# A change to a kernel

A Trainium2 kernel in Tile. Each change is traced through the code before it is run; then its result is given, and at the end why.

## The reference

~~~python
import numpy as np
import jax
import jax.numpy as jnp
def _softmax(x, axis=-1):
    return jax.nn.softmax(x, axis=axis)
def _gelu(x):
    return jax.nn.gelu(x, approximate=True)
def _silu(x):
    return jax.nn.silu(x)
def _sigmoid(x):
    return jax.nn.sigmoid(x)
def _layernorm(x, axis=-1, eps=1e-05):
    m = jnp.mean(x, axis=axis, keepdims=True)
    v = jnp.var(x, axis=axis, keepdims=True)
    return (x - m) / jnp.sqrt(v + eps)
def _scatter_add(tgt, idx, src, axis=0):
    return tgt.at[idx].add(src)
def _segment_sum(src, seg, n):
    return jax.ops.segment_sum(src, seg, n)
kernel_name = 'mk_adaln_d1_jaxref_r8_563a82'
def setup_inputs(seed: int=0):
    np.random.seed(seed)
    _w = jnp.asarray
    def _L0_attn_setup():
        import jax, jax.numpy as jnp
        import numpy as np
        D_HEAD = 64
        MASK_FILL = -1000000.0
        key = jax.random.key(seed)
        ks = jax.random.split(key, 5)
        batch, seq, d_model, n_heads, d_head = (4, 256, 128, 16, D_HEAD)
        bound_qkv = float(np.sqrt(6.0 / (d_model + n_heads * d_head)))
        bound_out = float(np.sqrt(6.0 / (d_head + n_heads * d_model)))
        return {'resid': jax.random.normal(ks[0], (batch, seq, d_model), dtype=jnp.float32), 'W_Q': jax.random.uniform(ks[1], (d_model, n_heads, d_head), jnp.float32, -bound_qkv, bound_qkv), 'W_K': jax.random.uniform(ks[2], (d_model, n_heads, d_head), jnp.float32, -bound_qkv, bound_qkv), 'W_V': jax.random.uniform(ks[3], (d_model, n_heads, d_head), jnp.float32, -bound_qkv, bound_qkv), 'W_out': jax.random.uniform(ks[4], (d_head, n_heads, d_model), jnp.float32, -bound_out, bound_out), 'b_out': jnp.zeros((d_model,), dtype=jnp.float32)}
    _L0_attn_in = _L0_attn_setup()
    def _L0_ffn_setup():
        import jax, jax.numpy as jnp
        import numpy as np
        from jax import lax
        D = 128
        H = 512
        E = 8
        TOPK = 2
        key = jax.random.key(seed)
        ks = jax.random.split(key, 7)
        s = 0.02
        return {'x': jax.random.normal(ks[0], (2, 256, D), dtype=jnp.float32), 'W1': jax.random.normal(ks[1], (E, D, H), dtype=jnp.float32) * s, 'b1': jnp.zeros((E, H), dtype=jnp.float32), 'W2': jax.random.normal(ks[2], (E, H, D), dtype=jnp.float32) * s, 'b2': jnp.zeros((E, D), dtype=jnp.float32), 'Wr': jax.random.normal(ks[3], (D, E), dtype=jnp.float32) * s, 'br': jnp.zeros((E,), dtype=jnp.float32)}
    _L0_ffn_in = _L0_ffn_setup()
    _L0_c = _w((lambda *s: np.random.randn(*s).astype(np.float32) * 0.05)(16, 128))
    _L0_wmod = _w((lambda *s: np.random.randn(*s).astype(np.float32) * 0.05)(128, 6 * 128) * 128 ** (-0.5))
    _d = {'L0_attn_resid': _L0_attn_in['resid'], 'L0_attn_W_Q': _L0_attn_in['W_Q'], 'L0_attn_W_K': _L0_attn_in['W_K'], 'L0_attn_W_V': _L0_attn_in['W_V'], 'L0_attn_W_out': _L0_attn_in['W_out'], 'L0_attn_b_out': _L0_attn_in['b_out'], 'L0_ffn_W1': _L0_ffn_in['W1'], 'L0_ffn_b1': _L0_ffn_in['b1'], 'L0_ffn_W2': _L0_ffn_in['W2'], 'L0_ffn_b2': _L0_ffn_in['b2'], 'L0_ffn_Wr': _L0_ffn_in['Wr'], 'L0_ffn_br': _L0_ffn_in['br'], 'L0_c': _L0_c, 'L0_wmod': _L0_wmod}
    _x0 = _d['L0_attn_resid']
    _d['L0_attn_resid'] = jax.random.normal(jax.random.fold_in(jax.random.key(seed), 1), (16, 512, 128), dtype=_x0.dtype)
    del _x0
    return _d
def reference(L0_attn_resid, L0_attn_W_Q, L0_attn_W_K, L0_attn_W_V, L0_attn_W_out, L0_attn_b_out, L0_ffn_W1, L0_ffn_b1, L0_ffn_W2, L0_ffn_b2, L0_ffn_Wr, L0_ffn_br, L0_c, L0_wmod):
    def _L0_attn_ref(resid, W_Q, W_K, W_V, W_out, b_out):
        import jax, jax.numpy as jnp
        import numpy as np
        D_HEAD = 64
        MASK_FILL = -1000000.0
        seq = resid.shape[1]
        d_head = W_Q.shape[-1]
        q = jnp.einsum('bsd,dhk->bshk', resid, W_Q)
        k = jnp.einsum('bsd,dhk->bshk', resid, W_K)
        v = jnp.einsum('bsd,dhk->bshk', resid, W_V)
        scores = jnp.einsum('bqhk,bkhd->bhqd', q, k.astype(q.dtype)) if False else jnp.einsum('bqhc,bshc->bhqs', q, k)
        scores = scores / jnp.sqrt(jnp.asarray(d_head, dtype=scores.dtype))
        causal_mask = jnp.triu(jnp.ones((seq, seq), dtype=bool), k=1)
        scores = jnp.where(causal_mask, MASK_FILL, scores)
        probs = jax.nn.softmax(scores, axis=-1)
        z = jnp.einsum('bhqs,bshc->bqhc', probs, v)
        out = jnp.einsum('bqhc,chd->bqd', z, W_out) + b_out
        return out
    def _L0_ffn_ref(x, W1, b1, W2, b2, Wr, br):
        import jax, jax.numpy as jnp
        import numpy as np
        from jax import lax
        D = 128
        H = 512
        E = 8
        TOPK = 2
        B, S, _ = x.shape
        xf = x.reshape(-1, D)
        logits = xf @ Wr + br
        topv, _ = lax.top_k(logits, TOPK)
        thresh = topv[:, TOPK - 1:TOPK]
        masked = jnp.where(logits >= thresh, logits, -jnp.inf)
        weights = jax.nn.softmax(masked, axis=-1)
        h = jax.nn.gelu(jnp.einsum('td,edh->eth', xf, W1) + b1[:, None, :], approximate=False)
        expert_out = jnp.einsum('eth,ehd->etd', h, W2) + b2[:, None, :]
        out = jnp.einsum('etd,te->td', expert_out, weights)
        return out.reshape(B, S, D)
    x = L0_attn_resid
    mod = (_silu(L0_c) @ L0_wmod).reshape(L0_c.shape[0], 6, 1, -1)
    sa, ca, ga, sb, cb, gb = (mod[:, 0], mod[:, 1], mod[:, 2], mod[:, 3], mod[:, 4], mod[:, 5])
    ga = (2 * (ga >= 0) - 1) * jnp.maximum(jnp.abs(ga), 0.25)
    gb = (2 * (gb >= 0) - 1) * jnp.maximum(jnp.abs(gb), 0.25)
    h = _layernorm(x, axis=-1) * (1 + ca) + sa
    x = x + ga * _L0_attn_ref(h, L0_attn_W_Q, L0_attn_W_K, L0_attn_W_V, L0_attn_W_out, L0_attn_b_out)
    h = _layernorm(x, axis=-1) * (1 + cb) + sb
    x = x + gb * _L0_ffn_ref(h, L0_ffn_W1, L0_ffn_b1, L0_ffn_W2, L0_ffn_b2, L0_ffn_Wr, L0_ffn_br)
    return x
_drawn_inputs = setup_inputs
def setup_inputs(seed=0):
    import zlib
    import numpy as np
    out = dict(_drawn_inputs(seed))
    spreads = {'L0_attn_b_out': (0.0, 0.338),
     'L0_ffn_b1': (0.0, 0.8),
     'L0_ffn_b2': (0.0, 0.487),
     'L0_ffn_br': (0.0, 0.46)}
    factors = {'L0_attn_W_Q': 8.0,
     'L0_attn_W_K': 8.0,
     'L0_attn_W_V': 4.134,
     'L0_attn_W_out': 4.081,
     'L0_ffn_W1': 5.97,
     'L0_ffn_W2': 5.39,
     'L0_ffn_Wr': 3.655}
    for name, (base, spread) in spreads.items():
        noise = np.random.default_rng([zlib.crc32(name.encode()), seed]).standard_normal(out[name].shape)
        drawn = base * np.exp(spread * noise) if base else spread * noise
        out[name] = jnp.asarray(drawn.astype(out[name].dtype))
    for name, factor in factors.items():
        out[name] = (out[name] * factor).astype(out[name].dtype)
    return out
~~~

## The kernel

This version passes the check below. Parts that the changes do not touch are left out, as marked.

~~~python
from contextlib import ExitStack
import concourse.bass as bass
import concourse.tile as tile
from concourse import mybir
from concourse._compat import with_exitstack
from concourse.bass import ts
from concourse.masks import make_causal_mask, make_identity
FP = mybir.dt.float32
I32 = mybir.dt.int32
AF = mybir.ActivationFunctionType
ALU = mybir.AluOpType
AX = mybir.AxisListType
P = 128
EPS = 1e-5
MASKED = -1e30
@with_exitstack
def kernel_body(
    ctx: ExitStack,
    tc: tile.TileContext,
    resid: bass.AP,
    w_q: bass.AP,
    w_k: bass.AP,
# ... lines 23 to 34 left out
):
    nc = tc.nc
    B, S, D = resid.shape
    NH, DH = w_q.shape[1:]
    E, _, HID = w1.shape
    assert D == P and 2 * DH == P and S == 512 and NH == 16 and E == 8
    NT = S // P
    NP = NH // 2
    VH = 2 if NH * DH > 512 else 1
    VW = NH * DH // VH
    NHC = HID // P
    DENSE = B - 1
    GROUPS = [list(range(0, B // 2)), list(range(B // 2, DENSE))]
    GROUP_OF = {b: g for g, members in enumerate(GROUPS) for b in members}
    TT = 256
    C = TT // P
    GT = [len(members) * NT for members in GROUPS]
    NST = [2 * n * P // TT + E - 1 for n in GT]
    ROWW = HID + NHC * D + D + NHC
    QSCALE = 1.0 / float(DH) ** 0.5
    const = ctx.enter_context(tc.tile_pool(name="const", bufs=1))
    work = ctx.enter_context(tc.tile_pool(name="work", bufs=2))
    small = ctx.enter_context(tc.tile_pool(name="small", bufs=3))
    ring = ctx.enter_context(tc.tile_pool(name="ring", bufs=4, space=bass.MemoryType.PSUM))
    def banks(name):
        return ring.tile([P, 2, 512], FP, tag="ring", name=name)
    def bank(name):
        return banks(name)[:, 0, :]
    rt = ctx.enter_context(tc.tile_pool(name="rt", bufs=1))
    dram = ctx.enter_context(tc.tile_pool(name="dram", bufs=1, space=bass.MemoryType.DRAM))
    ET = mybir.EngineType
    in_order = tc.manual_schedule(engines={ET.PE, ET.DVE, ET.Activation, ET.SP})
    in_order.__enter__()
    class Pinned:
        last, free = None, []
        def behind(self, ins, others):
            for other in others:
                tc.add_manual_dep(
                    ins,
                    other.name,
                    mybir.DependencyInfo(mybir.DependencyClass.NoSync, mybir.DependencyReason.DATA),
                    reason="program order",
                )
        def call(self, name, free, *args, **kw):
            made = getattr(nc.gpsimd, name)(*args, **kw)
            self.behind(made.ins, [self.last] if self.last else [])
            if free:
                self.free.append(made.ins)
            else:
                self.behind(made.ins, self.free)
                self.last, self.free = made.ins, []
            return made
        def __getattr__(self, name):
            return lambda *args, **kw: self.call(name, False, *args, **kw)
    gpsimd = Pinned()
    c_sb = const.tile([B, D], FP, name="c_sb")
    nc.sync.dma_start(out=c_sb, in_=c)
    x_tiles = {}
    def load_x(b):
        x = work.tile([P, NT, D], FP, tag="x", name=f"x_{b}", bufs=3)
        nc.sync.dma_start(out=x, in_=resid[b].rearrange("(t p) d -> p t d", p=P))
        x_tiles[b] = x
    load_x(0)
    wmod_sb = work.tile([P, 6, D], FP, tag="pT", name="wmod_sb")
    nc.scalar.dma_start(out=wmod_sb, in_=wmod.rearrange("k (j d) -> k j d", d=D))
    wq_sb = const.tile([P, NH * DH], FP, name="wq_sb")
    nc.scalar.dma_start(out=wq_sb, in_=w_q.rearrange("d h k -> d (h k)"))
    wk_sb = const.tile([P, NH * DH], FP, name="wk_sb")
    nc.sync.dma_start(out=wk_sb, in_=w_k.rearrange("d h k -> d (h k)"))
    wv_sb = const.tile([P, NH * DH], FP, name="wv_sb")
    nc.scalar.dma_start(out=wv_sb, in_=w_v.rearrange("d h k -> d (h k)"))
    load_x(1)
    wo_sb = const.tile([P, NP, D], FP, name="wo_sb")
# ... lines 108 to 110 left out
    bo_sb = const.tile([P, D], FP, name="bo_sb")
    nc.gpsimd.dma_start(out=bo_sb, in_=b_out.partition_broadcast(P))
    br_sb = const.tile([P, E], FP, name="br_sb")
    nc.gpsimd.dma_start(out=br_sb, in_=b_r.partition_broadcast(P))
    wr_sb = const.tile([P, E], FP, name="wr_sb")
    nc.gpsimd.dma_start(out=wr_sb, in_=w_r)
    b1_sb = const.tile([E * NHC, P], FP, name="b1_sb")
    nc.gpsimd.dma_start(out=b1_sb, in_=b1.rearrange("e (k p) -> (e k) p", p=P))
    ident = const.tile([P, P], FP, name="ident")
    make_identity(nc, ident)
    mask = const.tile([P, S], FP, name="mask")
    nc.gpsimd.memset(mask, 0.0)
    make_causal_mask(nc, mask[:, S - P : S], MASKED)
    half = const.tile([P, NT], FP, name="half")
    nc.gpsimd.memset(half, -0.5)
    sg = const.tile([B, D], FP, name="sg")
# ... lines 127 to 132 left out
    scT = const.tile([P, B], FP, name="scT")
# ... lines 134 to 137 left out
    modT = const.tile([P, 2, B], FP, name="modT")
# ... lines 139 to 143 left out
    graw = const.tile([B, 2 * D], FP, name="graw")
    nc.vector.tensor_copy(graw, ps[:B, : 2 * D])
    gneg = work.tile([B, 2 * D], FP, tag="o", name="gneg")
    nc.vector.tensor_scalar_mul(gneg, graw, -1.0)
    gate = const.tile([B, 2 * D], FP, name="gate")
# ... lines 149 to 155 left out
    shift_scale = const.tile([B, 2 * D], FP, name="shift_scale")
    nc.vector.tensor_copy(shift_scale, ps[:B, : 2 * D])
    nc.vector.tensor_scalar_add(shift_scale[:, D:], shift_scale[:, D:], 1.0)
    def gate_rows(b, k, name):
        ps = bank(f"ps_{name}_{b}")
        nc.tensor.matmul(ps[:, :D], ident[:B, b : b + 1].to_broadcast([B, P]), gate[:, k * D : (k + 1) * D], start=True, stop=True)
        g = small.tile([P, D], FP, tag="gate", name=f"{name}_{b}", bufs=2)
        nc.vector.tensor_copy(g, ps[:, :D])
        return g
    ps = bank("ps_b1")
    nc.tensor.transpose(ps[:, : E * NHC], b1_sb, ident[: E * NHC, : E * NHC])
    b1T = const.tile([P, E * NHC], FP, name="b1T")
    nc.vector.tensor_copy(b1T, ps[:, : E * NHC])
    wall = dram.tile([E * P, ROWW], FP, name="wall")
    zero = const.tile([P, 2 * D], FP, name="zero")
    nc.gpsimd.memset(zero, 0.0)
    hs = [dram.tile([NST[g] * TT, D], FP, name=f"hs_{g}") for g in range(len(GROUPS))]
    ys = [dram.tile([NST[g] * TT, D], FP, name=f"ys_{g}") for g in range(len(GROUPS))]
    def lay_out():
        nc.sync.dma_start(out=wall[:, :HID], in_=w1.rearrange("e d h -> (e d) h"))
        for k in range(NHC):
            nc.sync.dma_start(
                out=wall[:, HID + k * D : HID + (k + 1) * D].rearrange("(e p) d -> e p d", p=P),
                in_=w2[:, k * P : (k + 1) * P, :],
            )
        nc.sync.dma_start(
            out=wall[:, HID + NHC * D : HID + NHC * D + D].rearrange("(e p) d -> e p d", p=P),
            in_=b2.unsqueeze(1).to_broadcast([E, P, D]),
        )
        nc.sync.dma_start(
            out=wall[:, ROWW - NHC :].rearrange("(e p) k -> p e k", p=P),
            in_=b1T.rearrange("p (e k) -> p e k", k=NHC),
        )
        for g in range(len(GROUPS)):
            nc.sync.dma_start(
                out=hs[g].rearrange("(s p c) d -> p s (c d)", p=P, c=C),
                in_=zero.unsqueeze(1).to_broadcast([P, NST[g], 2 * D]),
            )
    after = const.tile([P, P], FP, name="after")
# ... lines 195 to 199 left out
    ones = const.tile([P, P], FP, name="ones")
    nc.gpsimd.memset(ones, 1.0)
    full_tiles = [n * P // TT for n in GT]
    tile_rows = const.tile([P, max(full_tiles)], FP, name="tile_rows")
    nc.gpsimd.iota(tile_rows, pattern=[[TT, max(full_tiles)]], base=0, channel_multiplier=0,
                   allow_small_or_imprecise_dtypes=True)
    slot_no = const.tile([P, max(NST)], FP, name="slot_no")
    nc.gpsimd.iota(slot_no, pattern=[[1, max(NST)]], base=0, channel_multiplier=0,
                   allow_small_or_imprecise_dtypes=True)
    part_no = const.tile([P, 1], FP, name="part_no")
# ... lines 210 to 213 left out
    def layernorm(b, which):
        x = x_tiles[b]
        n = f"{b}_{which}"
        st = small.tile([P, NT, nc.vector.BN_STATS_DIM], FP, tag="st", name=f"st_{n}", bufs=2)
        mv = small.tile([P, NT, nc.vector.BN_AGGR_DIM], FP, tag="mv", name=f"mv_{n}", bufs=2)
        for t in range(NT):
            nc.vector.bn_stats(out=st[:, t, :], in_=x[:, t, :])
            nc.vector.bn_aggr(out=mv[:, t, :], in_=st[:, t, :])
        rstd = small.tile([P, NT], FP, tag="rstd", name=f"rstd_{n}", bufs=2)
        nc.vector.tensor_scalar_add(rstd, mv[:, :, 1], EPS)
        gpsimd.tensor_tensor(rstd, rstd, half, ALU.pow)
        xn = work.tile([P, NT, D], FP, tag="xn", name=f"xn_{n}")
        xn_tiles[b, which] = (xn, mv, rstd)
    def normalise(b, which):
        xn, mv, rstd = xn_tiles[b, which]
        for t in range(NT):
            nc.vector.tensor_scalar(
                xn[:, t, :], x_tiles[b][:, t, :], mv[:, t, 0:1], rstd[:, t : t + 1], ALU.subtract, ALU.mult
            )
    def transposed(b, hT):
        xn, _, _ = xn_tiles.pop((b, 0))
        ps = bank(f"ps_hT_{b}")
        for t in range(NT):
            nc.tensor.transpose(ps[:, ts(t, P)], xn[:, t, :], ident)
        nc.scalar.activation(
            hT, ps, AF.Identity, bias=modT[:, 0, b : b + 1], scale=modT[:, 1, b : b + 1]
        )
    row_tiles = {}
    def modulation_rows(b):
        ps = bank(f"ps_row_{b}")
        nc.tensor.matmul(ps[:, : 2 * D], ident[:B, b : b + 1].to_broadcast([B, P]), shift_scale, start=True, stop=True)
        row = small.tile([P, 2 * D], FP, tag="row", name=f"row_{b}", bufs=2)
        row_tiles[b] = row
        evictions.append(lambda: nc.scalar.copy(row, ps[:, : 2 * D]))
    h2 = {}
    h2_rows = {b: dram.tile([S, D], FP, name=f"h2_rows_{b}") for b in range(B)}
    x_rows = {b: dram.tile([S, D], FP, name=f"x_rows_{b}") for b in range(DENSE)}
    def in_rows(a):
        return a.rearrange("(t p) d -> p t d", p=P)
    def second_norm(b):
        x = x_tiles[b]
        _, mv, rstd = xn_tiles[b, 1]
        xn, _, _ = xn_tiles.pop((b, 1))
        row = row_tiles.pop(b)
        off = small.tile([P, NT], FP, tag="off", name=f"off_{b}", bufs=2)
        nc.vector.scalar_tensor_tensor(off, mv[:, :, 0], -1.0, rstd, ALU.mult, ALU.mult)
        for t in range(NT):
            gpsimd.tensor_scalar(
                xn[:, t, :], x[:, t, :], rstd[:, t : t + 1], off[:, t : t + 1], ALU.mult, ALU.add
            )
        full = [P, NT, D]
        gpsimd.tensor_tensor(xn, xn, row[:, D:].unsqueeze(1).to_broadcast(full), ALU.mult)
        gpsimd.tensor_tensor(xn, xn, row[:, :D].unsqueeze(1).to_broadcast(full), ALU.add)
        h2[b] = xn
        if b != DENSE:
            nc.sync.dma_start(out=in_rows(x_rows[b]), in_=x)
        nc.sync.dma_start(out=in_rows(h2_rows[b]), in_=xn)
# ... lines 271 to 276 left out
    def project_qk(b, n):
        ps = banks(f"ps_qk_{b}_{n}")
        nc.tensor.matmul(ps[:, 0, :], wq_sb[:, ts(n, P)], hT1[b], start=True, stop=True)
        nc.tensor.matmul(ps[:, 1, :], wk_sb[:, ts(n, P)], hT1[b], start=True, stop=True)
        qk = work.tile([P, 2, S], FP, tag="qk", name=f"qk_{b}_{n}")
        qk_tiles[b, n] = qk
        evictions.append(lambda: nc.scalar.copy(qk, ps))
    def project_v(b, vh, half_of):
        if half_of == 0:
            v_tiles[b, vh] = work.tile([P, NT, VW], FP, tag="v", name=f"v_{b}_{vh}")
        v = v_tiles[b, vh]
        ps = banks(f"ps_v_{b}_{vh}_{half_of}")
        for k in range(2):
            t = 2 * half_of + k
            nc.tensor.matmul(ps[:, k, :], hT1[b][:, ts(t, P)], wv_sb[:, ts(vh, VW)], start=True, stop=True)
        evictions.append(lambda: nc.scalar.copy(v[:, 2 * half_of : 2 * half_of + 2, :], ps))
    def evict():
        while evictions:
            evictions.pop(0)()
    def scores(b, n, tiles):
        qk = qk_tiles[b, n]
        ps = banks(f"sc_{b}_{n}_{tiles[0]}")
        at = {}
# ... lines 300 to 309 left out
        p = work.tile([P, 2, off], FP, tag=f"p_{tiles[0]}", name=f"p_{b}_{n}_{tiles[0]}")
        den = small.tile([P, len(tiles), 2], FP, tag=f"den_{tiles[0]}", name=f"den_{b}_{n}_{tiles[0]}")
# ... lines 312 to 314 left out
    def masked_max(b, n, tiles, got):
        ps, p, _, at = got
        nmax = small.tile([P, len(tiles), 2], FP, tag=f"nmax_{tiles[0]}", name=f"nmax_{b}_{n}_{tiles[0]}")
# ... lines 318 to 331 left out
        return nmax
    def exps(tiles, got, nmax):
        _, p, den, at = got
        for k, i in enumerate(tiles):
            for j in range(2):
                r = slice(at[i], at[i] + (i + 1) * P)
                nc.scalar.activation(
                    p[:, j, r], p[:, j, r], AF.Exp, bias=nmax[:, k, j : j + 1], scale=-1.0,
                    accum_out=den[:, k, j : j + 1],
                )
    def divide(b, n, tiles, got):
        _, p, den, at = got
        rden = small.tile([P, len(tiles), 2], FP, tag=f"rden_{tiles[0]}", name=f"rden_{b}_{n}_{tiles[0]}")
        nc.vector.reciprocal(rden, den)
        for k, i in enumerate(tiles):
            for j in range(2):
                r = slice(at[i], at[i] + (i + 1) * P)
                gpsimd.tensor_scalar(p[:, j, r], p[:, j, r], rden[:, k, j : j + 1], 1.0, ALU.mult, ALU.mult)
    def transposes(b, n, tiles):
        if tiles[0] == 0:
            pT_tiles[b, n] = work.tile([P, 2, NT, S], FP, tag="pT", name=f"pT_{b}_{n}")
        pT = pT_tiles[b, n]
# ... lines 354 to 365 left out
        def copy():
            for i, off in copies:
                nc.vector.tensor_copy(
                    pT[:, :, : i + 1, ts(i, P)],
                    ps[:, :, off : off + (i + 1) * P].rearrange("p j (t q) -> p j t q", q=P),
                )
        return copy
    def z(b, n):
        v, pT = v_tiles[b, n // (NP // VH)], pT_tiles.pop((b, n))
# ... lines 375 to 385 left out
        zT = work.tile([P, S], FP, tag="zT", name=f"zT_{b}_{n}", bufs=NP + 2)
        nc.scalar.copy(zT, ps)
        zT_tiles[b, n] = zT
    def attend(cur, prev, nxt, first=(), middle=(), last=()):
        if cur:
            a = scores(*cur, (0, 1))
            c = scores(*cur, (2,))
            a_max = masked_max(*cur, (0, 1), a)
            exps((0, 1), a, a_max)
            c_max = masked_max(*cur, (2,), c)
            exps((2,), c, c_max)
        for task in first:
            task()
        if prev:
            copy = transposes(*prev, (3,))
        if nxt:
            project_qk(*nxt)
        if prev:
            copy()
        if cur:
            divide(*cur, (0, 1), a)
            divide(*cur, (2,), c)
        evict()
        if cur:
            d = scores(*cur, (3,))
            d_max = masked_max(*cur, (3,), d)
            exps((3,), d, d_max)
        if prev:
            z(*prev)
        for task in middle:
            task()
        if cur:
            copy = transposes(*cur, (0, 1))
            divide(*cur, (3,), d)
            copy()
            transposes(*cur, (2,))()
        for task in last:
            task()
    hT2 = {}
    attn_out = {}
    def project_out(b, half_of):
        if half_of == 0:
            attn_out[b] = bank(f"ps_o_{b}")
        ps = attn_out[b]
        for t in range(2 * half_of, 2 * half_of + 2):
            for n in range(NP):
                nc.tensor.matmul(
                    ps[:, ts(t, D)],
                    zT_tiles[b, n][:, ts(t, P)],
                    wo_sb[:, n, :],
                    start=(n == 0),
                    stop=(n == NP - 1),
                )
    def attended(b):
        x = x_tiles[b]
        ga = gate_rows(b, 0, "ga")
        o = work.tile([P, NT, D], FP, tag="o", name=f"o_{b}")
        ps3 = attn_out.pop(b).rearrange("p (t d) -> p t d", d=D)
        nc.vector.tensor_tensor(o, ps3, bo_sb.unsqueeze(1).to_broadcast([P, NT, D]), ALU.add)
        gpsimd.tensor_tensor(o, o, ga.unsqueeze(1).to_broadcast([P, NT, D]), ALU.mult)
        gpsimd.tensor_tensor(x, x, o, ALU.add)
    logit_banks = {}
    def logits(b):
        ps = bank(f"ps_r_{b}")
        for t in range(NT):
            nc.tensor.matmul(ps[:, ts(t, E)], hT2[b][:, ts(t, P)], wr_sb, start=True, stop=True)
        logit_banks[b] = ps
    most = const.tile([P, 1], FP, name="most")
    nc.vector.memset(most, 0.0)
    class Group:
        def __init__(self, g, tiles):
            self.wt = rt.tile([P, tiles, E], FP, tag="wt", name=f"wt_{g}")
            self.sel = rt.tile([P, tiles, E], FP, tag="sel", name=f"sel_{g}")
            self.more = rt.tile([P, tiles, E], FP, tag=f"more_{g}", name=f"more_{g}")
    groups = {}
    dense_wt = const.tile([P, NT, E], FP, name="dense_wt")
    def weights(b):
        ps = logit_banks.pop(b)
        lg = small.tile([P, NT, E], FP, tag="lg", name=f"lg_{b}", bufs=2)
        top = small.tile([P, NT, 8], FP, tag="top", name=f"top_{b}", bufs=2)
        den = small.tile([P, NT], FP, tag="rd", name=f"rd_{b}", bufs=2)
# ... lines 467 to 487 left out
    def first_layer_norm(b):
        layernorm(b, 0)
    def first_hT(b):
        hT1[b] = work.tile([P, S], FP, tag="hT1", name=f"hT1_{b}")
        transposed(b, hT1[b])
    def second_hT(b):
        hT2[b] = work.tile([P, S], FP, tag="hT2", name=f"hT2_{b}", bufs=1)
        ps = bank(f"ps_hT2_{b}")
        for t in range(NT):
            nc.tensor.transpose(ps[:, ts(t, P)], h2[b][:, t, :], ident)
        evictions.append(lambda: nc.scalar.copy(hT2[b], ps))
    def starting(b):
        return [
            lambda: first_layer_norm(b),
            lambda: normalise(b, 0),
            lambda: first_hT(b),
            lambda: project_v(b, 0, 0),
            lambda: project_v(b, 0, 1),
        ]
    def finishing(b):
        return [
            lambda: project_out(b, 0),
            lambda: (project_out(b, 1), attended(b)),
            lambda: modulation_rows(b),
            lambda: layernorm(b, 1),
            lambda: second_norm(b),
            lambda: second_hT(b),
            lambda: logits(b),
            lambda: weights(b),
        ]
    def route(g):
        G, gt, nst = groups[g], GT[g], NST[g]
        wt, sel = G.wt, G.sel
        full = [P, gt, E]
        def tmp(name):
            return rt.tile([P, gt, E], FP, tag=name, name=f"{name}_{g}")
        nth, nth2 = tmp("nth"), tmp("nth2")
        src, dst = sel, nth
        for step in (1, 2, 4):
            nc.vector.tensor_copy(dst[:, :, :step], src[:, :, :step])
            nc.vector.tensor_tensor(dst[:, :, step:], src[:, :, step:], src[:, :, : E - step], ALU.add)
            src, dst = dst, (nth2 if dst is nth else nth)
        nth = src
        first, second = tmp("first"), tmp("second")
        nc.vector.scalar_tensor_tensor(first, nth, 1.0, sel, ALU.is_equal, ALU.mult)
        nc.vector.scalar_tensor_tensor(second, nth, 2.0, sel, ALU.is_equal, ALU.mult)
        nc.vector.scalar_tensor_tensor(G.more, nth, 2.0, wt, ALU.is_gt, ALU.mult)
        any_more = rt.tile([P, 1], FP, tag="any_more", name=f"any_more_{g}")
        nc.vector.tensor_reduce(any_more, G.more.rearrange("p t e -> p (t e)"), AX.X, ALU.max)
        nc.vector.tensor_max(most, most, any_more)
        two, pos = nth, dst
        nc.vector.tensor_tensor(two, first, second, ALU.add)
        flat = two.rearrange("p t e -> p (t e)")
        ps = banks(f"ps_count_{g}")
        ps_before, ps_all = ps[:, 0, :], ps[:, 1, :]
        nc.tensor.matmul(ps_before[:, : gt * E], after, flat, start=True, stop=True)
        nc.tensor.matmul(ps_all[:, : gt * E], ones, flat, start=True, stop=True)
        yield
        carry = rt.tile([P, E, gt], FP, tag="carry", name=f"carry_{g}")
# ... lines 547 to 549 left out
        tot = rt.tile([P, E, gt], FP, tag="tot", name=f"tot_{g}")
        nc.vector.tensor_copy(tot, ps_all[:, : gt * E].rearrange("p (t e) -> p e t", e=E))
        upto = rt.tile([P, E, gt], FP, tag="upto", name=f"upto_{g}")
# ... lines 553 to 561 left out
        need = rt.tile([P, E, full_tiles[g]], FP, tag="need", name=f"need_{g}")
# ... lines 563 to 569 left out
        tiles_of = rt.tile([P, E], FP, tag="tiles_of", name=f"tiles_of_{g}")
        nc.vector.tensor_reduce(tiles_of, need, AX.X, ALU.add)
        end = rt.tile([P, E], FP, tag="end", name=f"end_{g}")
        nc.vector.tensor_tensor_scan(end, ones[:, :E], tiles_of, 0.0, ALU.mult, ALU.add)
        past = rt.tile([P, nst, E], FP, tag="past", name=f"past_{g}")
# ... lines 575 to 581 left out
        expert = rt.tile([P, nst], FP, tag="expert", name=f"expert_{g}")
        nc.vector.tensor_reduce(expert, past, AX.X, ALU.add)
        nc.vector.tensor_scalar(expert, expert, float(E - 1), float(P), ALU.min, ALU.mult)
        G.rows_of = rt.tile([P, nst], I32, tag=f"rows_of_{g}", name=f"rows_of_{g}")
        nc.vector.tensor_tensor(G.rows_of, expert, part_no.to_broadcast([P, nst]), ALU.add)
        yield
        start = rt.tile([P, E], FP, tag="start", name=f"start_{g}")
        nc.vector.tensor_tensor(start, end, tiles_of, ALU.subtract)
        nc.vector.tensor_scalar_mul(start, start, float(TT))
        nc.vector.tensor_tensor(upto, upto, tot, ALU.subtract)
        nc.vector.tensor_tensor(upto, upto, start.unsqueeze(2).to_broadcast([P, E, gt]), ALU.add)
        nc.vector.tensor_tensor(
# ... lines 594 to 598 left out
        G.slot = rt.tile([P, 2, gt], I32, tag="slot", name=f"slot_{g}", bufs=2)
        G.weight = rt.tile([P, 2, gt], FP, tag="weight", name=f"weight_{g}", bufs=2)
        slot = rt.tile([P, 2, gt], FP, tag="slotf", name=f"slotf_{g}")
        for r, chosen in enumerate((first, second)):
            nc.vector.tensor_tensor(two, pos, chosen, ALU.mult)
            nc.vector.tensor_reduce(slot[:, r, :], two, AX.X, ALU.add)
            nc.vector.tensor_tensor(two, wt, chosen, ALU.mult)
            nc.vector.tensor_reduce(G.weight[:, r, :], two, AX.X, ALU.add)
            if r == 0:
                yield
        nc.vector.tensor_copy(G.slot, slot)
    def scattering(g):
        G = groups[g]
        rows = {}
        def load(b):
            rows[b] = work.tile([P, NT, D], FP, tag="rows", name=f"rows_{b}")
            nc.sync.dma_start(out=rows[b], in_=in_rows(h2_rows[b]))
        def send(b, t, r):
            i = (b - GROUPS[g][0]) * NT + t
            ins = gpsimd.call(
                "indirect_dma_start",
                True,
                out=hs[g],
                out_offset=bass.IndirectOffsetOnAxis(ap=G.slot[:, r, i : i + 1], axis=0),
                in_=rows[b][:, t, :],
                in_offset=None,
            )
            tc.declare_no_dep(ins.ins, group=f"scatter_{g}", reason="rows of their own")
            tc.add_to_no_dep_group(f"scatter_{g}", ins.ins)
        load(GROUPS[g][0])
        for b in GROUPS[g]:
            for t in range(NT):
                for r in range(2):
                    if t == 1 and r == 1 and b + 1 in GROUPS[g]:
                        load(b + 1)
                    send(b, t, r)
                    yield
    def slot_weights(g, s):
        wts = work.tile([P, ROWW], FP, tag="wexp", name=f"wexp_{g}_{s}", bufs=3)
        gpsimd.indirect_dma_start(
            out=wts,
            out_offset=None,
            in_=wall,
            in_offset=bass.IndirectOffsetOnAxis(ap=groups[g].rows_of[:, s : s + 1], axis=0),
        )
        return wts
    def slot_load(g, s):
        h = work.tile([P, C, D], FP, tag="hrow", name=f"hrow_{g}_{s}", bufs=3)
        nc.sync.dma_start(out=h, in_=hs[g][s * TT : (s + 1) * TT, :].rearrange("(c p) d -> p c d", p=P))
        return h
    def slot_rows(g, s, h):
        ps = bank(f"ps_hs_{g}_{s}")
        for c in range(C):
            nc.tensor.transpose(ps[:, ts(c, P)], h[:, c, :], ident)
        hT = work.tile([P, TT], FP, tag="hsT", name=f"hsT_{g}_{s}", bufs=2)
        nc.vector.tensor_copy(hT, ps[:, :TT])
        return hT
    def slot_hidden(g, s, wts, hT):
        hid = work.tile([P, NHC, TT], FP, tag="qk", name=f"hid_{g}_{s}")
        ps = banks(f"ps_h_{g}_{s}")
        parts = [ps[:, k // 2, k % 2 * TT : (k % 2 + 1) * TT] for k in range(NHC)]
        for k in range(NHC):
            nc.tensor.matmul(parts[k], wts[:, ts(k, P)], hT, start=True, stop=True)
        for k in range(NHC):
            nc.scalar.activation(
                hid[:, k, :], parts[k], AF.Gelu, bias=wts[:, ROWW - NHC + k : ROWW - NHC + k + 1]
            )
        return hid
    def slot_out(g, s, wts, hid):
        ps = bank(f"ps_e_{g}_{s}")
        for c in range(C):
            for k in range(NHC):
                nc.tensor.matmul(
                    ps[:, ts(c, D)],
                    hid[:, k, ts(c, P)],
                    wts[:, HID + k * D : HID + (k + 1) * D],
                    start=(k == 0),
                    stop=(k == NHC - 1),
                )
        y = work.tile([P, C, D], FP, tag="yrow", name=f"yrow_{g}_{s}", bufs=2)
        nc.vector.tensor_tensor(
            y,
            ps[:, : C * D].rearrange("p (c d) -> p c d", d=D),
            wts[:, HID + NHC * D : HID + NHC * D + D].unsqueeze(1).to_broadcast([P, C, D]),
            ALU.add,
        )
        nc.sync.dma_start(out=ys[g][s * TT : (s + 1) * TT, :].rearrange("(c p) d -> p c d", p=P), in_=y)
    def slots(g):
        rows = {s: slot_load(g, s) for s in range(2)}
        wts = {s: slot_weights(g, s) for s in range(2)}
        hT = {0: slot_rows(g, 0, rows.pop(0))}
        hid = {}
        for s in range(NST[g] + 1):
            if s + 2 < NST[g]:
                rows[s + 2] = slot_load(g, s + 2)
            if s < NST[g]:
                hid[s] = slot_hidden(g, s, wts[s], hT.pop(s))
            if s + 1 < NST[g]:
                hT[s + 1] = slot_rows(g, s + 1, rows.pop(s + 1))
            if s > 0:
                slot_out(g, s - 1, wts.pop(s - 1), hid.pop(s - 1))
            if s + 2 < NST[g]:
                wts[s + 2] = slot_weights(g, s + 2)
            yield
    def combining(g):
        G = groups[g]
        for b in GROUPS[g]:
            x = work.tile([P, NT, D], FP, tag="x", name=f"x2_{b}", bufs=3)
            nc.sync.dma_start(out=x, in_=in_rows(x_rows[b]))
            got = work.tile([P, 2, NT, D], FP, tag="p_3", name=f"got_{b}")
            for t in range(NT):
                i = (b - GROUPS[g][0]) * NT + t
                for r in range(2):
                    gpsimd.indirect_dma_start(
                        out=got[:, r, t, :],
                        out_offset=None,
                        in_=ys[g],
                        in_offset=bass.IndirectOffsetOnAxis(ap=G.slot[:, r, i : i + 1], axis=0),
                    )
                    if (t, r) == (NT - 1, 1):
                        yield lambda b=b, x=x, got=got: combine(g, b, x, got)
                    else:
                        yield None
    def combine(g, b, x, got):
        G = groups[g]
        gb = gate_rows(b, 1, "gb")
        y = work.tile([P, NT, D], FP, tag="o", name=f"y_{b}")
        for t in range(NT):
            i = (b - GROUPS[g][0]) * NT + t
            nc.vector.tensor_scalar_mul(y[:, t, :], got[:, 0, t, :], G.weight[:, 0, i : i + 1])
            nc.vector.scalar_tensor_tensor(
                y[:, t, :], got[:, 1, t, :], G.weight[:, 1, i : i + 1], y[:, t, :], ALU.mult, ALU.add
            )
        nc.vector.tensor_tensor(y, y, gb.unsqueeze(1).to_broadcast([P, NT, D]), ALU.mult)
        nc.vector.tensor_tensor(y, y, x, ALU.add)
        nc.sync.dma_start(out=in_rows(out[b]), in_=y)
    def dense_load(e):
        wts = work.tile([P, ROWW], FP, tag="wexp", name=f"dense_w_{e}", bufs=3)
        nc.sync.dma_start(out=wts, in_=wall[e * P : (e + 1) * P, :])
        return wts
    def dense_hidden(e, wts, hT):
        hid = work.tile([P, NHC, S], FP, tag="v", name=f"dense_hid_{e}")
        for k in range(0, NHC, 2):
            ps = banks(f"ps_dh_{e}_{k}")
            for j in range(2):
                nc.tensor.matmul(ps[:, j, :], wts[:, ts(k + j, P)], hT, start=True, stop=True)
            for j in range(2):
                at = ROWW - NHC + k + j
                nc.scalar.activation(hid[:, k + j, :], ps[:, j, :], AF.Gelu, bias=wts[:, at : at + 1])
        return hid
    def dense_out(e, wts, hid, wt, y):
# ... lines 750 to 759 left out
        o = work.tile([P, NT, D], FP, tag="rows", name=f"dense_o_{e}")
# ... lines 761 to 771 left out
    def dense(b, hT, x, wt):
        gb = gate_rows(b, 1, "gb")
        y = work.tile([P, NT, D], FP, tag="o", name=f"dense_y_{b}")
        nc.vector.memset(y, 0.0)
        wts = {e: dense_load(e) for e in range(2)}
        hid = {}
        for e in range(E + 1):
            if e < E:
                hid[e] = dense_hidden(e, wts[e], hT)
            if e > 0:
                dense_out(e - 1, wts.pop(e - 1), hid.pop(e - 1), wt, y)
            if e + 2 < E:
                wts[e + 2] = dense_load(e + 2)
            yield
        nc.vector.tensor_tensor(y, y, gb.unsqueeze(1).to_broadcast([P, NT, D]), ALU.mult)
        nc.vector.tensor_tensor(y, y, x, ALU.add)
        nc.sync.dma_start(out=in_rows(out[b]), in_=y)
    def dense_rest(b):
        h = work.tile([P, NT, D], FP, tag="xn", name=f"rest_h_{b}")
        nc.sync.dma_start(out=h, in_=in_rows(h2_rows[b]))
        x = work.tile([P, NT, D], FP, tag="x", name=f"rest_x_{b}", bufs=3)
        nc.sync.dma_start(out=x, in_=in_rows(out[b]))
        hT = work.tile([P, S], FP, tag="hT2", name=f"rest_hT_{b}", bufs=1)
# ... lines 795 to 799 left out
        at = (b - GROUPS[g][0]) * NT
        for _ in dense(b, hT, x, groups[g].more[:, at : at + NT, :]):
            pass
    def take(tasks, n):
        for _ in range(n):
            if next(tasks, tasks) is tasks:
                return
# ... lines 807 to 810 left out
    routing = scattered = iter(())
    pairs = [(b, n) for b in range(B) for n in range(NP)]
    for at, (b, n) in enumerate(pairs):
        prev = pairs[at - 1] if at else None
        nxt = pairs[at + 1] if at + 1 < len(pairs) else None
        first, middle, last = [], [], []
        if n == 0 and b + 1 < B and b + 1 not in x_tiles:
            load_x(b + 1)
        if (b, n) == (0, 2):
            lay_out()
        if b + 1 < B:
            ln, norm, hT, v0, v1 = starting(b + 1)
            middle += {1: [ln], 2: [norm]}.get(n, [])
            first += {3: [hT], 5: [v0], 6: [v1]}.get(n, [])
        if n in (1, 2):
            first.append(lambda b=b, n=n: project_v(b, 1, n - 1))
        if b:
            o0, o1, row, ln, norm, hT, lg, wt = finishing(b - 1)
            first += {1: [o0], 2: [o1], 3: [row], 5: [hT], 6: [lg]}.get(n, [])
            middle += {3: [ln], 4: [norm], 6: [wt]}.get(n, [])
            if b - 1 == GROUPS[0][-1] and n == 7:
                routing, scattered = route(0), scattering(0)
        middle.append(lambda: take(routing, 1))
        if groups.get(0) and hasattr(groups[0], "slot") and n not in (2, 3, 4):
            middle.append(lambda: take(scattered, 2))
            last.append(lambda: take(scattered, 2))
        attend((b, n), prev, nxt, first, middle, last)
    take(scattered, 1000)
    attend(None, pairs[-1], None)
    ends = finishing(DENSE)
    ends.pop(0)()
    ends.pop(0)()
    routing = route(1)
    scattered = None
    for at, _ in enumerate(slots(0)):
        evict()
        if at % 2 == 0 and ends:
            ends.pop(0)()
        elif scattered is None:
            if next(routing, routing) is routing:
                scattered = scattering(1)
        else:
            take(scattered, 1 + at % 2)
    take(scattered, 1000)
    combined = combining(0)
    ready = None
    def gather(n):
        nonlocal ready
        for _ in range(n):
            now = next(combined, None)
            if ready is not None:
                ready()
            ready = now
    for at, _ in enumerate(slots(1)):
        gather(2)
    gather(1000 if ready is None else 0)
    for _ in range(2 * GT[0]):
        gather(1)
    combined = combining(1)
    for _ in dense(DENSE, hT2[DENSE], x_tiles[DENSE], dense_wt):
        gather(7)
    for _ in range(2 * GT[1]):
        gather(1)
    in_order.__exit__(None, None, None)
    nc.vector.tensor_scalar(most, most, 0.0, None, ALU.is_gt)
    ps = bank("ps_most")
    nc.tensor.matmul(ps[:, 0:1], ones, most, start=True, stop=True)
    some = const.tile([P, 1], I32, name="some")
    nc.vector.tensor_copy(some, ps[:, 0:1])
# ... lines 880 to 882 left out
_INS = [
# ... lines 884 to 898 left out
_OUTS = [((16, 512, 128), "float32")]
def kernel(**inputs):
# ... lines 901 to 907 left out
    for name in _INS:
        a = _np.ascontiguousarray(inputs[name])
        arrays[f"in_{name}_dram"] = a
        args.append(nc.dram_tensor(f"in_{name}_dram", a.shape, _mybir.dt.from_np(a.dtype), kind="ExternalInput").ap())
    for i, (shape, dtype) in enumerate(_OUTS):
        dt = _mybir.dt.from_np(_np.dtype(dtype))
        args.append(nc.dram_tensor(f"out_{i}_dram", shape, dt, kind="ExternalOutput").ap())
# ... lines 915 to 917 left out
    got = tuple(r.results[0][f"out_{i}_dram"] for i in range(len(_OUTS)))
    return got[0]
~~~

## The check

Each version is built for the chip and then run in the instruction-level simulator with its race detector on. The run must end, and the outputs must be finite and agree with the reference within bounds. A version can fail by a data race, a semaphore race, a deadlock, NaN or inf, wrong values, a read of memory that it has not written, or a refusal by the build. The simulator fills memory that was never written with NaN and refuses most reads of bytes that still belong to an earlier tile. Tile gives a tile its slot at its first write; tiles of one tag take their slots in the order in which the code first writes them, while other ready work may be reordered; a deadlock over slots is found when the kernel is built. The race detector takes semaphore waits and drains, with what follows from them, as order. Queue order serves between TensorE's matmuls and transposes, except in the row-tile case below; on another engine it does not order a compute instruction's write after an earlier compute instruction's read, whatever the distance. It also counts as data races, when nothing orders them, two engines on one PSUM bank and 32-partition quadrant, reads included; two matmuls from different row tiles of one tiling mode into one bank and quadrant; and two Pool instructions in which different Q7 cores both read or both write the same 16 partitions, the cores being counted from each operand's start partition. A wait on an engine's compute instruction covers its earlier compute instructions. Most reads of SBUF or PSUM bytes last written under another tensor's name are refused, padding included.

## Change 1, to the kernel above

~~~diff
--- before.py
+++ after.py
@@ -506,8 +506,7 @@
         ]
     def finishing(b):
         return [
-            lambda: project_out(b, 0),
-            lambda: (project_out(b, 1), attended(b)),
+            lambda: (project_out(b, 0), project_out(b, 1), attended(b)),
             lambda: modulation_rows(b),
             lambda: layernorm(b, 1),
             lambda: second_norm(b),
@@ -528,6 +527,7 @@
             nc.vector.tensor_tensor(dst[:, :, step:], src[:, :, step:], src[:, :, : E - step], ALU.add)
             src, dst = dst, (nth2 if dst is nth else nth)
         nth = src
+        yield
         first, second = tmp("first"), tmp("second")
         nc.vector.scalar_tensor_tensor(first, nth, 1.0, sel, ALU.is_equal, ALU.mult)
         nc.vector.scalar_tensor_tensor(second, nth, 2.0, sel, ALU.is_equal, ALU.mult)
@@ -535,20 +535,22 @@
         any_more = rt.tile([P, 1], FP, tag="any_more", name=f"any_more_{g}")
         nc.vector.tensor_reduce(any_more, G.more.rearrange("p t e -> p (t e)"), AX.X, ALU.max)
         nc.vector.tensor_max(most, most, any_more)
+        yield
         two, pos = nth, dst
         nc.vector.tensor_tensor(two, first, second, ALU.add)
         flat = two.rearrange("p t e -> p (t e)")
+        yield
         ps = banks(f"ps_count_{g}")
         ps_before, ps_all = ps[:, 0, :], ps[:, 1, :]
         nc.tensor.matmul(ps_before[:, : gt * E], after, flat, start=True, stop=True)
         nc.tensor.matmul(ps_all[:, : gt * E], ones, flat, start=True, stop=True)
-        yield
         carry = rt.tile([P, E, gt], FP, tag="carry", name=f"carry_{g}")
         nc.vector.memset(carry, 1.0)
         nc.vector.memset(carry[:, :, 0:1], 0.0)
         carry = carry.rearrange("p e t -> p (e t)")
         tot = rt.tile([P, E, gt], FP, tag="tot", name=f"tot_{g}")
         nc.vector.tensor_copy(tot, ps_all[:, : gt * E].rearrange("p (t e) -> p e t", e=E))
+        yield
         upto = rt.tile([P, E, gt], FP, tag="upto", name=f"upto_{g}")
         nc.vector.tensor_tensor_scan(
             upto.rearrange("p e t -> p (e t)"),
@@ -571,6 +573,7 @@
         nc.vector.tensor_reduce(tiles_of, need, AX.X, ALU.add)
         end = rt.tile([P, E], FP, tag="end", name=f"end_{g}")
         nc.vector.tensor_tensor_scan(end, ones[:, :E], tiles_of, 0.0, ALU.mult, ALU.add)
+        yield
         past = rt.tile([P, nst, E], FP, tag="past", name=f"past_{g}")
         wide = [P, nst, E]
         nc.vector.tensor_tensor(
@@ -581,6 +584,7 @@
         )
         expert = rt.tile([P, nst], FP, tag="expert", name=f"expert_{g}")
         nc.vector.tensor_reduce(expert, past, AX.X, ALU.add)
+        yield
         nc.vector.tensor_scalar(expert, expert, float(E - 1), float(P), ALU.min, ALU.mult)
         G.rows_of = rt.tile([P, nst], I32, tag=f"rows_of_{g}", name=f"rows_of_{g}")
         nc.vector.tensor_tensor(G.rows_of, expert, part_no.to_broadcast([P, nst]), ALU.add)
@@ -590,6 +594,7 @@
         nc.vector.tensor_scalar_mul(start, start, float(TT))
         nc.vector.tensor_tensor(upto, upto, tot, ALU.subtract)
         nc.vector.tensor_tensor(upto, upto, start.unsqueeze(2).to_broadcast([P, E, gt]), ALU.add)
+        yield
         nc.vector.tensor_tensor(
             pos,
             ps_before[:, : gt * E].rearrange("p (t e) -> p t e", e=E),
@@ -604,9 +609,9 @@
             nc.vector.tensor_reduce(slot[:, r, :], two, AX.X, ALU.add)
             nc.vector.tensor_tensor(two, wt, chosen, ALU.mult)
             nc.vector.tensor_reduce(G.weight[:, r, :], two, AX.X, ALU.add)
-            if r == 0:
-                yield
+            yield
         nc.vector.tensor_copy(G.slot, slot)
+        G.routed = True
     def scattering(g):
         G = groups[g]
         rows = {}
@@ -633,15 +638,20 @@
                         load(b + 1)
                     send(b, t, r)
                     yield
-    def slot_weights(g, s):
-        wts = work.tile([P, ROWW], FP, tag="wexp", name=f"wexp_{g}_{s}", bufs=3)
-        gpsimd.indirect_dma_start(
-            out=wts,
-            out_offset=None,
-            in_=wall,
-            in_offset=bass.IndirectOffsetOnAxis(ap=groups[g].rows_of[:, s : s + 1], axis=0),
-        )
-        return wts
+    blocks = {}
+    def weight_block(k):
+        blocks[k] = work.tile([P, 3, ROWW], FP, tag="pT", name=f"wexp_{k}")
+        for j in range(3):
+            if 3 * k + j < len(TILES):
+                g, s = TILES[3 * k + j]
+                gpsimd.indirect_dma_start(
+                    out=blocks[k][:, j, :],
+                    out_offset=None,
+                    in_=wall,
+                    in_offset=bass.IndirectOffsetOnAxis(ap=groups[g].rows_of[:, s : s + 1], axis=0),
+                )
+    def slot_weights(k):
+        return blocks[k // 3][:, k % 3, :]
     def slot_load(g, s):
         h = work.tile([P, C, D], FP, tag="hrow", name=f"hrow_{g}_{s}", bufs=3)
         nc.sync.dma_start(out=h, in_=hs[g][s * TT : (s + 1) * TT, :].rearrange("(c p) d -> p c d", p=P))
@@ -654,7 +664,7 @@
         nc.vector.tensor_copy(hT, ps[:, :TT])
         return hT
     def slot_hidden(g, s, wts, hT):
-        hid = work.tile([P, NHC, TT], FP, tag="qk", name=f"hid_{g}_{s}")
+        hid = work.tile([P, NHC, TT], FP, tag="p_3", name=f"hid_{g}_{s}")
         ps = banks(f"ps_h_{g}_{s}")
         parts = [ps[:, k // 2, k % 2 * TT : (k % 2 + 1) * TT] for k in range(NHC)]
         for k in range(NHC):
@@ -683,29 +693,30 @@
             ALU.add,
         )
         nc.sync.dma_start(out=ys[g][s * TT : (s + 1) * TT, :].rearrange("(c p) d -> p c d", p=P), in_=y)
-    def slots(g):
-        rows = {s: slot_load(g, s) for s in range(2)}
-        wts = {s: slot_weights(g, s) for s in range(2)}
-        hT = {0: slot_rows(g, 0, rows.pop(0))}
+    TILES = [(g, s) for g in range(len(GROUPS)) for s in range(NST[g])]
+    def slots():
+        n = len(TILES)
+        rows = {k: slot_load(*TILES[k]) for k in range(2)}
+        hT = {0: slot_rows(*TILES[0], rows.pop(0))}
         hid = {}
-        for s in range(NST[g] + 1):
-            if s + 2 < NST[g]:
-                rows[s + 2] = slot_load(g, s + 2)
-            if s < NST[g]:
-                hid[s] = slot_hidden(g, s, wts[s], hT.pop(s))
-            if s + 1 < NST[g]:
-                hT[s + 1] = slot_rows(g, s + 1, rows.pop(s + 1))
-            if s > 0:
-                slot_out(g, s - 1, wts.pop(s - 1), hid.pop(s - 1))
-            if s + 2 < NST[g]:
-                wts[s + 2] = slot_weights(g, s + 2)
-            yield
+        for k in range(n + 1):
+            if k + 2 < n:
+                rows[k + 2] = slot_load(*TILES[k + 2])
+            if k < n:
+                hid[k] = slot_hidden(*TILES[k], slot_weights(k), hT.pop(k))
+            if k + 1 < n:
+                hT[k + 1] = slot_rows(*TILES[k + 1], rows.pop(k + 1))
+            if k > 0:
+                slot_out(*TILES[k - 1], slot_weights(k - 1), hid.pop(k - 1))
+            if k % 3 == 0 and k > 0 and k + 3 < n:
+                weight_block(k // 3 + 1)
+            yield k
     def combining(g):
         G = groups[g]
         for b in GROUPS[g]:
             x = work.tile([P, NT, D], FP, tag="x", name=f"x2_{b}", bufs=3)
             nc.sync.dma_start(out=x, in_=in_rows(x_rows[b]))
-            got = work.tile([P, 2, NT, D], FP, tag="p_3", name=f"got_{b}")
+            got = work.tile([P, 2, NT, D], FP, tag="got", name=f"got_{b}")
             for t in range(NT):
                 i = (b - GROUPS[g][0]) * NT + t
                 for r in range(2):
@@ -733,7 +744,7 @@
         nc.vector.tensor_tensor(y, y, x, ALU.add)
         nc.sync.dma_start(out=in_rows(out[b]), in_=y)
     def dense_load(e):
-        wts = work.tile([P, ROWW], FP, tag="wexp", name=f"dense_w_{e}", bufs=3)
+        wts = work.tile([P, ROWW], FP, tag="qk", name=f"dense_w_{e}")
         nc.sync.dma_start(out=wts, in_=wall[e * P : (e + 1) * P, :])
         return wts
     def dense_hidden(e, wts, hT):
@@ -820,57 +831,64 @@
             lay_out()
         if b + 1 < B:
             ln, norm, hT, v0, v1 = starting(b + 1)
-            middle += {1: [ln], 2: [norm]}.get(n, [])
-            first += {3: [hT], 5: [v0], 6: [v1]}.get(n, [])
+            middle += {1: [ln], 3: [norm]}.get(n, [])
+            first += {5: [hT], 6: [v0], 7: [v1]}.get(n, [])
         if n in (1, 2):
             first.append(lambda b=b, n=n: project_v(b, 1, n - 1))
         if b:
-            o0, o1, row, ln, norm, hT, lg, wt = finishing(b - 1)
-            first += {1: [o0], 2: [o1], 3: [row], 5: [hT], 6: [lg]}.get(n, [])
-            middle += {3: [ln], 4: [norm], 6: [wt]}.get(n, [])
-            if b - 1 == GROUPS[0][-1] and n == 7:
-                routing, scattered = route(0), scattering(0)
+            o, row, ln, norm, hT, lg, wt = finishing(b - 1)
+            first += {1: [o], 2: [row], 4: [hT], 5: [lg]}.get(n, [])
+            middle += {2: [ln], 5: [wt]}.get(n, [])
+            last += {2: [norm]}.get(n, [])
+            for g, members in enumerate(GROUPS):
+                if b - 1 == members[-1] and n == 6:
+                    routing = route(g)
+                    if g == 0:
+                        scattered = scattering(g)
         middle.append(lambda: take(routing, 1))
-        if groups.get(0) and hasattr(groups[0], "slot") and n not in (2, 3, 4):
-            middle.append(lambda: take(scattered, 2))
+        last.append(lambda: take(routing, 1))
+        if 0 in groups and hasattr(groups[0], "routed") and n not in (1, 2):
+            middle.append(lambda: take(scattered, 1))
             last.append(lambda: take(scattered, 2))
         attend((b, n), prev, nxt, first, middle, last)
     take(scattered, 1000)
+    weight_block(0)
     attend(None, pairs[-1], None)
     ends = finishing(DENSE)
     ends.pop(0)()
-    ends.pop(0)()
-    routing = route(1)
     scattered = None
-    for at, _ in enumerate(slots(0)):
-        evict()
-        if at % 2 == 0 and ends:
-            ends.pop(0)()
-        elif scattered is None:
-            if next(routing, routing) is routing:
-                scattered = scattering(1)
-        else:
-            take(scattered, 1 + at % 2)
-    take(scattered, 1000)
-    combined = combining(0)
-    ready = None
+    ready = []
     def gather(n):
-        nonlocal ready
         for _ in range(n):
             now = next(combined, None)
-            if ready is not None:
-                ready()
-            ready = now
-    for at, _ in enumerate(slots(1)):
-        gather(2)
-    gather(1000 if ready is None else 0)
-    for _ in range(2 * GT[0]):
-        gather(1)
+            ready.append(now)
+            if len(ready) > 6:
+                now = ready.pop(0)
+                if now is not None:
+                    now()
+    for at in slots():
+        evict()
+        if at == 0:
+            weight_block(1)
+        take(routing, 2)
+        if hasattr(groups[1], "routed"):
+            if at < NST[0]:
+                if at % 2 == 1 and ends:
+                    ends.pop(0)()
+                if scattered is None:
+                    scattered = scattering(1)
+                take(scattered, 2)
+            if at == NST[0] - 1:
+                take(scattered, 1000)
+            if at == NST[0]:
+                combined = combining(0)
+            if at >= NST[0]:
+                gather(2)
+    gather(2 * NT * len(GROUPS[0]))
     combined = combining(1)
     for _ in dense(DENSE, hT2[DENSE], x_tiles[DENSE], dense_wt):
         gather(7)
-    for _ in range(2 * GT[1]):
-        gather(1)
+    gather(2 * GT[1])
     in_order.__exit__(None, None, None)
     nc.vector.tensor_scalar(most, most, 0.0, None, ALU.is_gt)
     ps = bank("ps_most")
~~~

### Trace

1. Hunks, in order.
 - `finishing`: both `project_out` halves and `attended` become one task; touches the ring bank `ps_o_b`, seven tasks instead of eight.
 - `route`: yields are moved and added; `ps_count` bank pair, `rt` tags with bufs=1, new flag `G.routed`.
 - `weight_block` replaces per-tile weight gathers: tag "pT", `[P, 3, ROWW]`, bufs=2.
 - `hid` moves from "qk" to "p_3"; `got` gets its own tag; `dense_w` moves from "wexp" (3) to "qk" (2).
 - `slots()` runs over both groups' `TILES`.
 - The main loop shifts tasks between n values; routing is taken twice per attend; scattering waits for `routed`.
 - The tail has a new `gather` with a lag of 6, and new placing of `ends`, scattering and combining.

2. Sizes. NT=4, GT=[32,28], NST=[39,35], so 74 tiles; ROWW=512+512+128+4=1156. A block takes 3·4624=13872 B, below the 16384 B of `[P, 2, NT, S]` in "pT". `hid` is 4·256·4=4096 B; "p_3" already held the 4096 B `got`. "qk" grows from 4096 to 4624 B, twice. "got" adds 8192 B and "wexp" gives back 13872 B. The total shrinks.

3. Merged output task, n=1. zT(b-1,7) is written by `z` in attend (b,0), ahead of `first` of (b,1). `layernorm` follows at n=2 middle, after `attended`. `row` is issued at n=2 first and evicted in that attend's `evict()`; `second_norm` runs in `last` of n=2, after it. `second_hT` is n=4 and evicted there; `logits` is n=5 first and `weights` n=5 middle. Every producer is ahead of its reader.

4. Start tasks for b+1: ln n=1, norm n=3, hT n=5, v0 n=6, v1 n=7. Is hT1 ready for `project_qk(*nxt)` with nxt=(b+1,0)? That call is at n=7; hT1 was written at n=5. The "v" tag (2): v(b+1,0) is first written at the eviction of n=6, and v(b,0) was last read by z(b,3) in attend (b,4). The "xn" tag (2): xn(b-1,1) is first written at n=2 last and read by n=4; xn(b+1,0) is written at n=3 and read at n=5. Both older holders ended in the previous b. The mv/rstd pairs: two are live at most, n=1 to n=3 and within n=2. These close.

5. Route trips. The printed yields give eleven `next` calls to reach `G.routed` (parts of `route` are left out). Route(0) starts at (8,6), after `weights(7)` at (8,5): calls 1-2 at (8,6), 3-4 at (8,7), 5-6 at (9,0), 7-8 at (9,1), 9-10 at (9,2), 11 at (9,3). Can wt_1, which shares the one "wt" slot with wt_0, be first written before route(0) ends? That is `weights(8)` at (9,5) middle, two attends later. It closes. Route(1) starts at (15,6), after `weights(14)` at (15,5).

6. Ring pressure. `ps_count_0` is held from call 4, (8,7) last, to call 10, (9,2) last. At (9,1): count, V awaiting eviction, O and G make four. G is copied and O read by DVE work already coded, so T and Q get slots. At (9,2): count, V, row and T make four, and Q is the fifth. Does PE stall for ever? T's `copy()` is coded after `project_qk` but needs only T, and nothing ahead of it on DVE needs Q; it frees T. V's eviction likewise stands ahead of Q's on ScalarE. In the tail, `ps_count_1` is held until at=2, where each slot tile uses short-lived banks. No cycle.

7. Scattering(0) starts at (9,4), three sends per attend in six attends per b; 64 sends end around b=12, and `take(scattered, 1000)` stands before the slots anyway. `G.slot` is written before `routed`.

8. Weight blocks. `weight_block(0)` is coded before `attend(None, ...)`. "pT" then holds pT(15,6), whose z ran in attend (15,7), and pT(15,7), still needed. Block 0 takes the former. Block 1 is issued at at=0, after z(15,7). At k=3 block 2 needs block 0's slot; `slot_out` of tile 2 at k=3 is its last reader and stands ahead. Middle: k=36 issues block 13, tiles 39-41, reading `rows_of` of group 1, written in route call 8. Last: k=69 gives block 24 (72<74); k=72 gives 75<74 false. Tiles 72, 73 use j=0,1; j=2 is unwritten, and k=74 only reads `slot_weights(73)`. Nothing unwritten is read.

9. Route(1) in the slots: four calls by (15,7), then two per tile: 5-6 at at=0, 7-8 at 1, 9-10 at 2, the 11th at 3. Scattering(1) makes 56 sends two at a time, at=3 to 30. Is tile 39's `slot_load` too early? It is coded at k=37, while the `take(scattered, 1000)` safety stands only at at=38. Since the sends end at 30, the load follows all of them; a few unseen yields would leave the margin intact. `ends` pops six tasks at 3,5,7,9,11,13; the row eviction is at 4 before `second_norm` at 7, and hT2's at 10 before `logits` at 11.

10. Combining(0) starts at at=39, after `slot_out` of tile 38 within k=39. Every ys[0] write is coded ahead. `gather(2)` over 36 trips plus 64 more drains all 64 yields. The lag: yield 8 is called back at call 14; x2_2 and got_2 come at call 17, so the slots beside live x_15 suffice.

11. Dense weights with two slots. `wts[e + 2] = dense_load(e + 2)` runs at e=0 while dense_w_0 still has its reader, `dense_out(0)`, at e=1. SP, kept in order, stalls on w2. Does anything before `dense_out(0)` need a later SP DMA? `gather(7)` at e=0 issues x2_8's load behind w2 and seven gathers into got_8, but no combine: that callback is call 14, at e=1, after `dense_out(0)`. PE proceeds to `dense_hidden(1)` with w1 already loaded, then `dense_out(0)` frees w0. (`dense_out` is partly left out; its Pool work, if any, stands behind gathers that need only earlier ys writes.)

12. The later trips of that stall: x loads are at calls 1,9,17,25,33,41,49, and combines at 14,22,30,38,46,54,62, in iterations 1,3,4,5,6,7,8. An x load in iteration e' sits behind w(e'+2), freed by `dense_out(e')` in e'+1. The loads are in e'=0,1,2,3,4,5,6; each combine is at least one iteration later. y's slot in "o", beside dense_y, waits on the previous out DMA, itself behind the weight load of that combine's iteration; consecutive combines never share an iteration. The final load is w7 at e=5. No cycle. In `dense_rest` (partly left out), the same call has no gathers interleaved.

13. Races: new gathers write whole 128-partition rows, and slots pass through Tile's releases. The `free` scatters are followed by `self.behind(made.ins, self.free)`. GpSimd's new operands are SBUF or DRAM, as the Trainium skill's PSUM page requires.

14. No fault was found. The riskiest new access is the w2 load into a two-slot "qk"; the line closing it is `if len(ready) > 6:`, which keeps `combine` behind `dense_out(0)`. Next is tile 39's load at k=37, closed by the count of sends ending at 30. The forecast is a pass, with residual doubt in the omitted lines.

Verdict before the run: it passes the check (chance of passing: 85 in 100).

### Result

The version passed the check. It also gave the right result on a Trainium2 chip.

## Why change 1 passed

A near version gave wrong values:

~~~text
output 0 (16, 512, 128): relative error 1.300e-01 (under 2e-2 is asked for); farthest at (9, 141, 41): -3.106536865234375 for -5.318650722503662
~~~

From that version to this one:

~~~diff
--- before.py
+++ after.py
@@ -857,4 +857,5 @@
     ends = finishing(DENSE)
     ends.pop(0)()
+    scattered = None
     ready = []
     def gather(n):
@@ -875,8 +876,7 @@
                 if at % 2 == 1 and ends:
                     ends.pop(0)()
-                if at == 2:
+                if scattered is None:
                     scattered = scattering(1)
-                if at >= 2:
-                    take(scattered, 2)
+                take(scattered, 2)
             if at == NST[0] - 1:
                 take(scattered, 1000)
~~~

In the tail, `scattering(1)` may start only once `route(1)` has set `G.routed`. The printed `route` has ten yields and its left-out lines one more, so the flag comes at call 12. Calls 1 to 4 fall in (15,6) and (15,7); `take(routing, 2)` makes 5-6 at `at` 0, 7-8 at 1, 9-10 at 2, and the eleventh and twelfth at 3. The block under `hasattr(groups[1], "routed")` is therefore first entered at `at` 3.

The near version started the scatter with `if at == 2:` inside that block, a trip on which the block was still skipped. `scattered` kept the exhausted generator of `scattering(0)`, so `take(scattered, 2)` and `take(scattered, 1000)` sent nothing. `hs[1]` held only the zeros of `lay_out`, and group 1's experts ran on zero rows: finite but wrong. The message fits, since its farthest element is in batch 9 and group 1 is batches 8 to 14.

This version sets `scattered = None` before the loop and tests `if scattered is None:`, so the start follows the flag whatever trip below `NST[0]` it comes on. The 56 sends then fill `at` 3 to 30, ahead of tile 39's `slot_load` at k=37. The rule is plain Python control flow in the code.

The trace in hindsight. The forecast was right. Step 9 decided it: "the 11th at 3", then 56 sends over trips 3 to 30, before the load at k=37. The recount agrees on the trips. It never quoted `scattered = None` or `if scattered is None:`, the pair that makes the start follow the flag, and step 14 ranked the two-slot dense weights first instead. One reason in step 14 is false: `if len(ready) > 6:` is not what keeps `combine` behind `dense_out(0)`. The e=0 trip makes only seven `gather` calls, so the eighth yield, which carries the first callback, comes at e=1 after `dense_out(0)` even with no lag. The order that the step states does hold. Steps 5 and 9 rested on `route` having no yield in its left-out lines; it has one there, so the flag comes at call 12, still in the same attend and on the same trip. Steps 11 and 12 left part of `dense_out` open; the pass shows that it causes no build deadlock there, and the chip run gave the right result too.

To carry over. When a generator's start is tied to both a flag and a loop index, count the calls to the trip on which the flag is set, and check that the start condition can still be true then and that the variable no longer holds an exhausted generator.
